# A change to a kernel

A Trainium2 kernel in raw Bass. Each change is traced through the code before it is run; then its result is given, and at the end why.

## The inputs

From the reference program:

~~~python
kernel_name = 'mk_rec_standalone_d1_rec_r8_666160'
_drawn_inputs = setup_inputs
def setup_inputs(seed: int=0):
    np.random.seed(seed)
    _w = jnp.asarray
    def _rec_inputs():
        import jax
        import jax.numpy as jnp
        _rk = jax.random.key(seed)
        r_x_ids = jax.random.randint(jax.random.fold_in(_rk, 1), (12500,), 0, 12500, jnp.int32)
        return r_x_ids
    r_x_ids = _rec_inputs()
    def _L0_rec_setup():
        import jax, jax.numpy as jnp
        import numpy as np
        N = 12500
        E = 400000
        D = 128
        NEG_SLOPE = 0.2
        def _spmm(row, col, vals, x):
            msg = vals[:, None] * x[col]
            return jax.ops.segment_sum(msg, row, num_segments=N)
        def _layer(x_prev, row, col, vals, W_a, b_a, W_b, b_b):
            h = _spmm(row, col, vals, x_prev)
            z = (h + x_prev) @ W_a.T + b_a + h * x_prev @ W_b.T + b_b
            return jnp.where(z >= 0, z, NEG_SLOPE * z)
        key = jax.random.key(seed)
        ks = jax.random.split(key, 16)
        x_ids = jnp.arange(N, dtype=jnp.int64) if jax.config.jax_enable_x64 else jnp.arange(N, dtype=jnp.int32)
        row = jax.random.randint(ks[0], (E,), 0, N)
        col = jax.random.randint(ks[1], (E,), 0, N)
        vals = jax.random.uniform(ks[2], (E,), dtype=jnp.float32)
        def xavier(k, shape):
            fan_in, fan_out = (shape[1], shape[0])
            limit = float(np.sqrt(6.0 / (fan_in + fan_out)))
            return jax.random.uniform(k, shape, jnp.float32, -limit, limit)
        emb = xavier(ks[3], (N, D))
        inp = {'x_ids': x_ids, 'row': row, 'col': col, 'vals': vals, 'emb': emb}
        names = ['W1_1', 'W1_2', 'W2_1', 'W2_2', 'W3_1', 'W3_2']
        for i, nm in enumerate(names):
            inp[nm] = xavier(ks[4 + i], (D, D))
            inp['b' + nm[1:]] = jnp.zeros((D,), jnp.float32)
        return inp
    _L0_rec_all = _L0_rec_setup()
    _L0_rec_in = {k: v for k, v in _L0_rec_all.items() if k in ('row', 'col', 'vals', 'emb', 'W1_1', 'b1_1', 'W1_2', 'b1_2', 'W2_1', 'b2_1', 'W2_2', 'b2_2', 'W3_1', 'b3_1', 'W3_2', 'b3_2')}
    del _L0_rec_all
    return {'r_x_ids': r_x_ids, 'L0_rec_row': _L0_rec_in['row'], 'L0_rec_col': _L0_rec_in['col'], 'L0_rec_vals': _L0_rec_in['vals'], 'L0_rec_emb': _L0_rec_in['emb'], 'L0_rec_W1_1': _L0_rec_in['W1_1'], 'L0_rec_b1_1': _L0_rec_in['b1_1'], 'L0_rec_W1_2': _L0_rec_in['W1_2'], 'L0_rec_b1_2': _L0_rec_in['b1_2'], 'L0_rec_W2_1': _L0_rec_in['W2_1'], 'L0_rec_b2_1': _L0_rec_in['b2_1'], 'L0_rec_W2_2': _L0_rec_in['W2_2'], 'L0_rec_b2_2': _L0_rec_in['b2_2'], 'L0_rec_W3_1': _L0_rec_in['W3_1'], 'L0_rec_b3_1': _L0_rec_in['b3_1'], 'L0_rec_W3_2': _L0_rec_in['W3_2'], 'L0_rec_b3_2': _L0_rec_in['b3_2']}
def setup_inputs(seed=0):
    import zlib
    import numpy as np
    out = dict(_drawn_inputs(seed))
    spreads = {'L0_rec_b1_1': (0.0, 0.1),
     'L0_rec_b1_2': (0.0, 0.1),
     'L0_rec_b2_1': (0.0, 0.1),
     'L0_rec_b2_2': (0.0, 0.1),
     'L0_rec_b3_1': (0.0, 2.0),
     'L0_rec_b3_2': (0.0, 2.0)}
    factors = {'L0_rec_W1_2': 64.0}
    for name, (base, spread) in spreads.items():
        noise = np.random.default_rng([zlib.crc32(name.encode()), seed]).standard_normal(out[name].shape)
        drawn = base * np.exp(spread * noise) if base else spread * noise
        out[name] = jnp.asarray(drawn.astype(out[name].dtype))
    for name, factor in factors.items():
        out[name] = (out[name] * factor).astype(out[name].dtype)
    return out
~~~

## The kernel

This version passes the check below. Parts that the changes do not touch are left out, as marked.

~~~python
from contextlib import ExitStack
import concourse.bass as bass
from concourse import mybir
F32 = mybir.dt.float32
BF16 = mybir.dt.bfloat16
I32 = mybir.dt.int32
U8 = mybir.dt.uint8
ALU = mybir.AluOpType
ACT = mybir.ActivationFunctionType
AX = mybir.AxisListType
P = 128
N = 12500
E = 400000
D = 128
LAYERS = 3
SLOPE = 0.2
DMA = 16
BLK = 125
NB = N // BLK
NBD = 112
PAIR = 2 * BLK
COLS = E // P
TILES1 = E // P + NB
TABW = -(-TILES1 // P)
LT = TABW * P
LANES = 25
WINDOWS = [COLS // LANES, TILES1 // LANES]
USED = [COLS, TILES1]
assert COLS % LANES == 0 and TILES1 % LANES == 0 and WINDOWS[0] % 2 == 1 and WINDOWS[1] % 2 == 1
WMAX = max(WINDOWS)
RUN = 8
RUNS = 5
SLOTS = RUN * RUNS
assert LANES * P + NB * 2 * (RUN - 1) <= P * SLOTS
BANKB = 20
OHW = LANES * NB
BANKW = BANKB * LANES
BANKS = NB // BANKB
BIG = 8192.0
assert P * SLOTS + 3 * P < BIG
ACTL = 19
HW = 475
HBANKS = 7
HR = 4
CH = 4
GE = P * CH
AU = 16
MR = 8
PR = 8
LEAD = 3
DP = 128
GROUPS = -(-(E // GE + NB) // DP) * DP
SLOTS2 = GROUPS * GE
GPP = GROUPS // DP
SPP = SLOTS2 // DP
assert GROUPS % DP == 0
CHUNKS = GROUPS * P
BATCH = 4
CB = 4
ABODIES = GROUPS // AU
BU = 10
TB = -(-((E + 6 * NB * NB) // CH // P + NB) // BU) * BU
BBODIES = TB // BU
TBW = -(-TB // P)
GTW = -(-GROUPS // P)
SELB = 5
AHEAD = 3
CR = 5
CQ = 2
ZC = 224
assert ABODIES * ZC >= N and ABODIES * ZC == 12544 and TB == 1000 and GROUPS % AU == 0 and AU == CB * BATCH and AU % MR == 0
UNITS = [P, GE]
DUMPS = [LT * P // RUN, SLOTS2 // RUN]
SPARE = RUNS * P
ZW = SLOTS2 * 2 // P // 4 + 32
QHI = 512.0
PHI = 32.0
DSTEPS = N // PAIR
DU = 10
XST = NB * DMA
DST = DSTEPS * DMA
ROUND = 12582912.0
def graph_layers(nc, ids, row, col, vals, emb, weights, biases, out):
    ctx = ExitStack()
    with ctx:
        def sb(name, shape, dt=F32):
            return ctx.enter_context(nc.sbuf_tensor(name, shape, dt))
        def sem(name):
            return ctx.enter_context(nc.semaphore(name))
        def dram(name, shape, dt=F32):
            return nc.dram_tensor(name, shape, dt, kind="Internal").ap()
# ... lines 92 to 95 left out
        tile_base = dram("tile_base", [P, TBW])
        slot_cols = dram("slot_cols", [SLOTS2], U8)
        messages = dram("messages", [CHUNKS + 1, CH * D + CH])
        hT = sb("hT", [P, ABODIES * ZC])
        xb = sb("xb", [BLK, NB, D])
        work = sb("work", [P, 20560])
# ... lines 102 to 135 left out
        ps = ctx.enter_context(nc.psum_tensor("ps", [P, 8, 512], F32))
# ... lines 137 to 152 left out
        ROWW = NBD * LANES
# ... lines 154 to 166 left out
        SLOTW = LANES * SLOTS
# ... lines 168 to 170 left out
        in_slot = [hT[:, IS0 + q * SLOTW:IS0 + (q + 1) * SLOTW].rearrange("p (l c) -> p l c", c=SLOTS) for q in range(2)]
        assert IS0 + 2 * SLOTW <= ABODIES * ZC
        zeros = hT[:, 12544 - 2000:12544 - 2000 + ZW]
        assert ZW <= 2000 - 1
# ... lines 175 to 178 left out
        OHR = 4
        slot_tmp = hT[0:DP, 2 * SPP:3 * SPP]
        AOH0 = 0
        col_hot = work[0:BLK, AOH0:AOH0 + OHR * GE].rearrange("c (n s) -> c n s", n=OHR)
        MSG0 = AOH0 + OHR * GE
        msg = work[:, MSG0:MSG0 + MR * GE].rearrange("p (n x) -> p n x", n=MR)
        CK0 = 0
        REC = CH * D + CH
        ck = work[:, CK0:CK0 + BU * REC].rearrange("p (n x) -> p n x", n=BU)
        assert BU * REC <= MSG0 + MR * GE
        VAL0 = MSG0 + MR * GE
        val_of = work[:, VAL0:VAL0 + GROUPS * CH]
        VN0 = VAL0 + GROUPS * CH
        val_now = work[:, VN0:VN0 + AU * CH]
        CV0 = VN0 + AU * CH
        col_row = wu[:, 4 * CV0:4 * CV0 + CB * BATCH * GE].rearrange("c (h x) -> c h x", h=CB)
        RR0 = CV0 + CB * BATCH * GE // 4
        idx = wi[:, RR0:RR0 + 2 * BU]
        base = work[:, RR0 + 2 * BU:RR0 + 4 * BU]
        TBL0 = RR0 + 4 * BU
        chunk_idx = work[:, TBL0:TBL0 + TB]
        base_of = work[:, TBL0 + TB:TBL0 + 2 * TB]
        group_at = wi[0:1, TBL0 + 2 * TB:TBL0 + 2 * TB + GROUPS]
        row_at = wi[0:1, TBL0 + 2 * TB + GROUPS:TBL0 + 3 * TB + GROUPS]
        SEL0 = TBL0 + 3 * TB + GROUPS
        sel = work[:, SEL0:SEL0 + SELB * CH * BLK].rearrange("p (n j r) -> p n j r", n=SELB, j=CH)
        slot_row = work[0:DP, SEL0:SEL0 + SPP].rearrange("p (c j) -> p c j", j=CH)
# ... lines 206 to 221 left out
        delta_t = hb[0:NBD, 2 * (TS0 + CQ * CR * P // 2):2 * (TS0 + CQ * CR * P // 2) + 2 * TB].rearrange("c (t h) -> c t h", h=2)
        assert TS0 + CQ * CR * P // 2 + TB <= ABODIES * ZC
        part = [ps[:, n % 5, (n // 5) * P:(n // 5) * P + BLK] for n in range(BU)]
        zps = [ps[:, q, 0:PAIR] for q in range(2)]
# ... lines 226 to 258 left out
        moved_ready = sem("moved_ready")
        act_copies = sem("act_copies")
        parts_link = sem("parts_link")
        parts_ready = sem("parts_ready")
# ... lines 263 to 271 left out
        slots_stored = sem("slots_stored")
        cols_stored = sem("cols_stored")
        offsets_ready = sem("offsets_ready")
        offsets_stored = sem("offsets_stored")
# ... lines 276 to 278 left out
        cstep_used = sem("cstep_used")
        col_row_in = [sem(f"col_row_in{h}") for h in range(CB)]
        vals_turned = sem("vals_turned")
        vals_kept = sem("vals_kept")
        val_now_ready = sem("val_now_ready")
        col_hot_ready = sem("col_hot_ready")
        expanded = sem("expanded")
        msg_ready = [sem(f"msg_ready{e}") for e in range(2)]
# ... lines 287 to 299 left out
        new_ready = sem("new_ready")
        new_turned = sem("new_turned")
        xb_ready = sem("xb_ready")
        CONSTS = 21
        WOFF = [0, WINDOWS[0]]
        WALL = WINDOWS[0] + WINDOWS[1]
        TURNS = [(f, g0, min(g0 + 4, TABW)) for g0 in range(0, TABW, 4) for f in range(2)]
        HCREDIT = HR
        SCREDIT = 2
        CCREDIT = CQ
        BCREDIT = 2 * BU
        ACREDIT = PR // 2
        ROFF = [[0, 0], [(WINDOWS[0] // 2 + 1) * 2 * DMA, WINDOWS[0] // 2 * 2 * DMA]]
        NAMES = "first count cursor run0 phase at n_runs start_run shift change high".split()
        def window_tab(name, W):
            k = NAMES.index(name)
            return wtab[0:NBD, k * WMAX:k * WMAX + W]
        def window_delta(W):
            at = OH0 + len(NAMES) * WMAX
            return wb[0:NBD, 2 * at:2 * at + 2 * W].rearrange("b (w h) -> b w h", h=2)
# ... lines 320 to 322 left out
        def keep_turned(eng, copy, field, *how):
            rows_ = (packed[1], value[1])[field].rearrange("p (t g) -> p g t", g=TABW)
            for m, (f, g0, g1) in enumerate(TURNS):
                if f == field:
                    eng.wait_ge(turned, m + 1)
                    copy(rows_[:, g0:g1, :], ps[:, m % 8, 0:(g1 - g0) * P].rearrange("p (g t) -> p g t", t=P),
                         *how).then_inc(turned_kept[f], 1)
        def pairs(eng, first, count, step):
            with eng.Fori(first, first + count) as i:
                for q in range(2):
                    step(i, q)
        def steps_of_dense(eng, step):
            for k in range(DU):
                step(0, k, k)
            with eng.Fori(1, DSTEPS // DU - 1) as i:
                for k in range(DU):
                    step(i, k, None)
            for k in range(DU):
                step(DSTEPS // DU - 1, k, DSTEPS - DU + k)
        def step_before(i, k):
            return (i, k - 1) if k else (i - 1, DU - 1)
        last_step = (DSTEPS // DU - 1, DU - 1)
        def columns(i, k):
            return bass.ds(i * (DU * PAIR) + k * PAIR, PAIR)
        def after(b, k):
            return b is None or b >= k
        block = ctx.enter_context(nc.Block())
        @block.gpsimd
        def _(pool):
            g = nc.gpsimd
            def fill(t, v):
                g.memset(t, v).then_inc(const_ready, 1)
            def count(t, pattern, base_=0, mul=0):
                g.iota(t, pattern=pattern, base=base_, channel_multiplier=mul,
                       allow_small_or_imprecise_dtypes=True).then_inc(const_ready, 1)
# ... lines 358 to 360 left out
            fill(pick_b[:, :], 0.0)
            pool.wait_ge(const_ready, 4)
            g.affine_select(out=before_f[:, :], in_=ones_f[:, :], compare_op=ALU.is_gt, fill=0.0,
                            base=0, pattern=[[1, P]], channel_multiplier=-1).then_inc(const_ready, 1)
# ... lines 365 to 368 left out
            fill(pick_b[:, NB - 1:NB], 1.0)
            pool.wait_ge(const_ready, 8)
            g.affine_select(out=change_f[:, :], in_=ident[:, :], compare_op=ALU.not_equal, fill=-1.0,
                            base=-1, pattern=[[1, P]], channel_multiplier=-1).then_inc(const_ready, 1)
# ... lines 373 to 382 left out
            count(back_b[:, :], [[-1, NB]], base_=NB - 1)
            count(iota_b[:, :], [[1, NB]])
            count(iota_run.rearrange("b (k p) -> b k p", k=RUNS), [[1, RUNS], [RUNS, P]])
            pool.sem_inc(hist_done, HCREDIT)
            pool.sem_inc(steps_used, SCREDIT)
            pool.sem_inc(cstep_used, CCREDIT)
            pool.sem_inc(part_ready, BCREDIT)
            pool.sem_inc(part_added, BU)
            for e in range(2):
                pool.sem_inc(msg_ready[e], ACREDIT)
            pool.sem_inc(expanded, OHR)
            pool.sem_inc(xb_ready, 1)
            def taken_up():
                pool.sem_inc(pool_groups, 1)
            pool.wait_ge(ids_ready, 1)
            taken_up()
            for k in range(NB):
                pool.indirect_dma_start(
                    out=xb[:, k, :], out_offset=None, in_=emb,
                    in_offset=bass.IndirectOffsetOnAxis(ap=ids_t[:, k:k + 1], axis=0),
                ).then_inc(x0_got, DMA)
            pool.wait_ge(zero_filled, 9 * DMA)
            def scatter(p, i, q, first):
                pool.wait_ge(stage_ready, WOFF[p] + i * 2 + (q + 1))
                if not (first and q == 0):
                    pool.wait_ge(scattered[p][1 - q], i * (RUNS * DMA) + q * (RUNS * DMA))
                taken_up()
                for k in range(RUNS):
                    pool.indirect_dma_start(
                        out=sorted_edges[p],
                        out_offset=bass.IndirectOffsetOnAxis(ap=run_idx[:, q, k:k + 1], axis=0),
                        in_=stage[:, q, k * RUN:(k + 1) * RUN, :].rearrange("p c f -> p (c f)"), in_offset=None,
                        compute_op=ALU.add,
                    ).then_inc(scattered[p][q], DMA)
            for p in range(2):
                scatter(p, 0, 0, True)
                scatter(p, 0, 1, True)
                pairs(pool, 1, WINDOWS[p] // 2 - 1, lambda i, q: scatter(p, i, q, False))
                scatter(p, WINDOWS[p] // 2, 0, False)
            with pool.Fori(0, LAYERS) as la:
                for n in range(MR):
                    pool.wait_ge(msg_stored[n], la * (GROUPS // MR * DMA) + GROUPS // MR * DMA)
                pool.wait_ge(slots_stored, DMA)
                taken_up()
                with pool.Fori(0, BBODIES // 2) as i:
                    for h in range(2):
                        pool.wait_ge(idx_ready, la * BBODIES + i * 2 + (h + 1))
                        for n in range(BU):
                            pool.wait_ge(part_ready, la * TB + i * (2 * BU) + (BCREDIT - BU + h * BU + n + 1))
                            taken_up()
                            pool.indirect_dma_start(
                                out=ck[:, n, :], out_offset=None, in_=messages,
                                in_offset=bass.IndirectOffsetOnAxis(ap=idx[:, h * BU + n:h * BU + n + 1], axis=0),
                            ).then_inc(gathered[n], DMA)
        @block.sync
        def _(sp):
            for k, src in enumerate((row, col, vals)):
                dst = (raw_row, raw_col, raw_val)[k]
                sp.dma_start(dst, src.rearrange("(p c) -> p c", p=P)).then_inc(edges_in, DMA)
            sp.dma_start(ids_c[:, :], ids.rearrange("(c r) -> c r", r=BLK)).then_inc(ids_in, DMA)
            for k, w in enumerate(weights):
                sp.dma_start(w_raw[:, k, :], w).then_inc(w_in, DMA)
            for k, b in enumerate(biases):
                sp.dma_start(bias[:, 1 + k % 2, k // 2:k // 2 + 1], b.rearrange("(d a) -> d a", a=1)).then_inc(w_in, DMA)
            sp.wait_ge(zeros_ready, 1)
            for p in range(2):
                size = (DUMPS[p] + SPARE) * RUN * 2 // P // 4
                assert size <= ZW
                to = sorted_edges[p].rearrange("(p t) c -> p (t c)", p=P)
                for k in range(4):
                    sp.dma_start(to[:, k * size:(k + 1) * size], zeros[:, 0:size]).then_inc(zero_filled, DMA)
            sp.dma_start(messages[CHUNKS:CHUNKS + 1, :], zeros[0:1, 0:REC]).then_inc(zero_filled, DMA)
            sp.wait_ge(x0_got, NB * DMA)
            for k in range(0, NB, NB // 4):
                sp.dma_start(out.rearrange("(n r) f -> r n f", r=BLK)[:, k:k + NB // 4, 0:D],
                             xb[:, k:k + NB // 4, :]).then_inc(x_stored, DMA)
            def load_rows(p, i, q, first):
                if not first:
                    sp.wait_ge(rank_ready, WOFF[p] + i * 2 + (q - 1))
                for h in range(2):
                    sp.dma_start(rows[h:h + 1, q, :].rearrange("a (b l) -> a b l", l=LANES),
                                 lane_places[h:h + 1, :, bass.ds(i * (2 * LANES) + q * LANES, LANES)]).then_inc(rows_in[q], DMA)
            for p in range(2):
                sp.wait_ge(places_ready, p + 1)
                sp.dma_start(lane_places.rearrange("h b l -> b h l")[:, :, 0:USED[p]], place_hl[:, :, 0:USED[p]]).then_inc(places_stored, DMA)
                sp.wait_ge(places_stored, (p + 1) * DMA)
                sp.wait_ge(run_tab_ready, p + 1)
                load_rows(p, 0, 0, True)
                load_rows(p, 0, 1, True)
                pairs(sp, 1, WINDOWS[p] // 2 - 1, lambda i, q: load_rows(p, i, q, False))
                load_rows(p, WINDOWS[p] // 2, 0, False)
                sp.wait_ge(scattered[p][0], (WINDOWS[p] // 2 + 1) * RUNS * DMA)
                sp.wait_ge(scattered[p][1], WINDOWS[p] // 2 * RUNS * DMA)
                if p == 0:
                    sp.dma_start(unsorted.rearrange("p g l f -> p (g l f)"),
                                 sorted_edges[0][0:DUMPS[0], :].rearrange("(p t) c -> p (t c)", p=P)).then_inc(recs_in, DMA)
                else:
                    sp.dma_start(slots_in.rearrange("p c f -> p (c f)"),
                                 sorted_edges[1][0:DUMPS[1], :].rearrange("(p t) c -> p (t c)", p=DP)).then_inc(slots_got, DMA)
            sp.wait_ge(cols_ready, 1)
            sp.dma_start(slot_cols.rearrange("(p c) -> p c", p=DP), slot_col).then_inc(cols_stored, DMA)
            sp.wait_ge(offsets_ready, 3)
            sp.dma_start(group_offsets, start_groups[:, :]).then_inc(offsets_stored, DMA)
            sp.dma_start(tile_rows, start_rows[:, :]).then_inc(offsets_stored, DMA)
            sp.dma_start(tile_base, start_base[:, :]).then_inc(offsets_stored, DMA)
            sp.wait_ge(offsets_stored, 3 * DMA)
            sp.dma_start(group_at, group_offsets.rearrange("p t -> (p t)")[0:GROUPS].rearrange("(a t) -> a t", a=1)).then_inc(offsets_in, DMA)
            sp.dma_start(row_at, tile_rows.rearrange("p t -> (p t)")[0:TB].rearrange("(a t) -> a t", a=1)).then_inc(offsets_in, DMA)
            sp.dma_start(base_of, tile_base.rearrange("p t -> (p t)")[0:TB].rearrange("(a t) -> a t", a=1).to_broadcast([P, TB])).then_inc(offsets_in, DMA)
            sp.dma_start(messages[0:CHUNKS, CH * D:REC].rearrange("(p c) j -> p c j", p=DP), slot_row).then_inc(slots_stored, DMA)
            sp.wait_ge(cols_stored, DMA)
            cols_of = slot_cols.rearrange("(n c) -> n c", c=BATCH * GE)
            new_out = out.rearrange("(n h r) (l d) -> n l r h d", h=2, r=BLK, d=D)
            with sp.Fori(0, LAYERS) as la:
                def load_cols(i, h):
                    sp.dma_start(col_row[:, h, :], cols_of[bass.ds(i * CB + h, 1), :].to_broadcast([P, BATCH * GE])).then_inc(col_row_in[h], DMA)
                def store_messages(i, last):
                    for n in range(AU):
                        sp.wait_ge(msg_ready[n % 2], la * (GROUPS // 2) + i * (AU // 2) + (ACREDIT + n // 2 + 1))
                        sp.dma_start(messages[bass.ds(i * (AU * P) + n * P, P), 0:CH * D], msg[:, n % MR, :]).then_inc(msg_stored[n % MR], DMA)
                        if n % BATCH == BATCH - 1 and not last:
                            sp.wait_ge(col_hot_ready, la * GROUPS + i * AU + (n + 1))
                            load_cols(i + 1, n // BATCH)
                for h in range(CB):
                    load_cols(0, h)
                with sp.Fori(0, ABODIES - 1) as i:
                    store_messages(i, False)
                store_messages(ABODIES - 1, True)
                with sp.Fori(0, DSTEPS // DU) as i:
                    for k in range(DU):
                        sp.wait_ge(xb_ready, la * DSTEPS + i * DU + (k + 2))
                        sp.dma_start(new_out[bass.ds(i * DU + k, 1), bass.ds(la + 1, 1), :, :, :].rearrange("a b r h d -> (a b r) h d"),
                                     xb[:, bass.ds(i * (2 * DU) + 2 * k, 2), :]).then_inc(x_stored, DMA)
            sp.wait_ge(x_stored, 4 * DMA + LAYERS * DST)
        @block.scalar
        def _(act):
            s = nc.scalar
            act.wait_ge(const_ready, CONSTS)
            def stage_window(p, i, q, first):
                if not first:
                    act.wait_ge(scattered[p][q], i * (RUNS * DMA))
                s.activation(run_idx[:, q, :], run_tab[:, :, bass.ds(i * 2 + q, 1)].rearrange("p k a -> p (k a)"), ACT.Copy)
                act.wait_ge(ordered, WOFF[p] + i * 2 + (q + 1))
                s.activation(stage[:, q, :, :], ps[:, 6 + q, 0:2 * SLOTS].rearrange("p (f c) -> p c f", f=2),
                             ACT.Copy).then_inc(stage_ready, 1)
            def find_parts(p, i, q, first):
                n = WOFF[p] + i * 2 + q
                act.wait_ge(part_found, n + 1)
                if not first:
                    act.wait_ge(ordered, n - 1)
                act.sem_inc(act_copies, 1)
                for k in range(ACTL):
                    last = s.activation(to_part[q][:, k, :], iota_p[:, :], ACT.Abs, bias=place[:, q, 2, k:k + 1], scale=-1.0)
                last.then_inc(parts_link, 1)
                act.wait_ge(parts_link, n + 1)
                s.activation(to_part[q][:, 0:ACTL, :], to_part[q][:, 0:ACTL, :], ACT.Relu, bias=1.0,
                             scale=-1.0).then_inc(parts_ready, 1)
            def both(p, i, q):
                find_parts(p, i + q, 1 - q, False)
                stage_window(p, i, q, False)
            for p in range(2):
                act.wait_ge(run_tab_ready, p + 1)
                find_parts(p, 0, 0, True)
                find_parts(p, 0, 1, True)
                stage_window(p, 0, 0, True)
                find_parts(p, 1, 0, False)
                stage_window(p, 0, 1, True)
                pairs(act, 1, WINDOWS[p] // 2 - 1, lambda i, q: both(p, i, q))
                stage_window(p, WINDOWS[p] // 2, 0, False)
                if p == 0:
                    keep_turned(act, s.activation, 1, ACT.Copy)
            act.wait_ge(vals_turned, GPP)
            for k in range(GPP):
                s.activation(val_of.rearrange("p (t k j) -> p k j t", k=GPP, j=CH)[:, k, :, :],
                             ps[:, k, 0:CH * DP].rearrange("p (j t) -> p j t", j=CH), ACT.Copy).then_inc(vals_kept, 1)
            act.wait_ge(vals_kept, GPP)
            with act.Fori(0, LAYERS) as la:
                def free_message(eng, i, n, first):
                    if n >= MR:
                        eng.wait_ge(msg_stored[n % MR], la * (GROUPS // MR * DMA) + i * (AU // MR * DMA) + (n // MR) * DMA)
                    elif not first:
                        eng.wait_ge(msg_stored[n % MR], la * (GROUPS // MR * DMA) + i * (AU // MR * DMA))
                def keep_messages(i, first):
                    act.wait_ge(msg_ready[0], la * (GROUPS // 2) + i * (AU // 2) + ACREDIT)
                    s.activation(val_now, val_of[:, bass.ds(i * (AU * CH), AU * CH)], ACT.Copy).then_inc(val_now_ready, 1)
                    act.wait_ge(val_now_ready, la * ABODIES + i + 1)
                    for n in range(0, AU, 2):
                        act.wait_ge(expanded, la * GROUPS + i * AU + (OHR + n + 1))
                        free_message(act, i, n, first)
                        for j in range(CH):
                            last = s.activation(msg[:, n % MR, j * D:(j + 1) * D], ps[:, n % PR, j * D:(j + 1) * D], ACT.Copy,
                                                scale=val_now[:, n * CH + j:n * CH + j + 1])
                        last.then_inc(msg_ready[0], 1)
                keep_messages(0, True)
                with act.Fori(1, ABODIES) as i:
                    keep_messages(i, False)
                with act.Fori(0, BBODIES // 2) as i:
                    for h in range(2):
                        act.wait_ge(part_ready, la * TB + i * (2 * BU) + (BCREDIT + (h - 1) * BU))
                        at = bass.ds(i * (2 * BU) + h * BU, BU)
                        s.activation(base[:, h * BU:(h + 1) * BU], base_of[:, at], ACT.Copy)
                        s.activation(idx[:, h * BU:(h + 1) * BU], chunk_idx[:, at], ACT.Copy).then_inc(idx_ready, 1)
                act.wait_ge(x_stored, la * DST + 4 * DMA)
                def keep_rows(i, k):
                    act.wait_ge(new_turned, la * DSTEPS + i * DU + (k + 1))
                    act.sem_inc(act_copies, 1)
                    s.activation(xb[:, bass.ds(i * (2 * DU) + 2 * k, 2), :], tps[k % 2], ACT.Copy).then_inc(xb_ready, 1)
                def add_bias(i, k, b):
                    act.wait_ge(z_ready, la * DSTEPS + i * DU + (k + 1))
                    if after(b, 2):
                        act.wait_ge(new_ready, la * DSTEPS + i * DU + (k - 1))
                    s.activation(biased[k % 2], zps[k % 2], ACT.Identity, bias=b_now[:, 0:1]).then_inc(biased_ready, 1)
                    if after(b, 1):
                        keep_rows(*step_before(i, k))
                steps_of_dense(act, add_bias)
                keep_rows(*last_step)
        @block.tensor
        def _(pe):
            t = nc.tensor
            pe.wait_ge(const_ready, CONSTS)
            pe.wait_ge(ids_float, 1)
            t.transpose(ps[0:BLK, 7, 0:NB], ids_f[:, :], ident[0:NB, 0:NB]).then_inc(ids_turned, 1)
            pe.wait_ge(w_in, 4 * LAYERS * DMA)
            for k in range(2 * LAYERS):
                last = t.transpose(ps[:, 5 + k // 4, (k % 4) * D:(k % 4 + 1) * D], w_raw[:, k, :], ident[:, :])
            last.then_inc(w_turned, 1)
            pe.wait_ge(w_ready, 1)
            asked = [0]
            def when_asked():
                asked[0] += 1
                pe.wait_ge(tab_asked, asked[0])
            def count_lanes(p):
                spans = [(c, c * HW, min((c + 1) * HW, USED[p])) for c in range(HBANKS)]
                pe.wait_ge(hot_ready, p * NB + 1)
                for c, l0, l1 in spans:
                    t.matmul(ps[0:NBD, c, 0:l1 - l0], pick_b[:, NBD:2 * NBD], hot[0][:, l0:l1], start=True, stop=True,
                             skip_group_check=True)
                with pe.Fori(0, NB // HR) as j:
                    for r in range(HR):
                        pe.wait_ge(hot_ready, j * HR + (p * NB + r + 1))
                        for c, l0, l1 in spans:
                            last = t.matmul(ps[0:NBD, c, 0:l1 - l0], pick_b[:, bass.ds(j * HR + r, NBD)], hot[r][:, l0:l1],
                                            start=False, stop=True, skip_group_check=True)
                        last.then_inc(hist_done, 1)
            def earlier(dst, src):
                return t.matmul(dst, before_f[0:NBD, 0:NBD], src, start=True, stop=True)
            def run_tables(p):
                W = WINDOWS[p]
# ... lines 631 to 638 left out
                def step(w, q):
                    pe.wait_ge(steps_ready, WOFF[p] + w + 1)
                    for k in range(RUNS):
                        last = t.matmul(ps[:, k, bass.ds(w * 2, 2)], run_step[:, q, k * P:(k + 1) * P],
                                        delta[:, bass.ds(w, 1), :].rearrange("b a h -> b (a h)"), start=True, stop=True)
                    last.then_inc(steps_used, 1)
                pairs(pe, 0, W // 2, lambda i, q: step(i * 2 + q, q))
                step(W - 1, 0)
            def rank(p, i, q, first):
                n = i * 2 + q
                pe.wait_ge(rows_in[q], i * (2 * DMA) + (ROFF[p][q] + 2 * DMA))
                pe.wait_ge(onehot_ready, n + WOFF[p] + 1)
                if not first:
                    pe.wait_ge(rank_read, n + WOFF[p])
                for k in range(BANKS):
# ... lines 654 to 659 left out
            def order(p, i, q, first):
                n = WOFF[p] + i * 2 + q
                pe.wait_ge(moved_ready, n + 1)
                pe.wait_ge(parts_ready, n + 1)
                if not first:
                    pe.wait_ge(stage_ready, n - 1)
                for k in range(LANES):
                    last = t.matmul(ps[:, 6 + q, 0:2 * SLOTS], to_part[q][:, k, :],
                                    moved[q][:, k, :, :].rearrange("p f c -> p (f c)"), start=k == 0, stop=k == LANES - 1)
                last.then_inc(ordered, 1)
            def both(p, i, q):
                rank(p, i + 1, q, False)
                order(p, i, q, False)
# ... lines 673 to 715 left out
            for k in range(GPP):
                for j in range(CH):
                    last = t.transpose(ps[:, k, j * DP:(j + 1) * DP],
                                       slots_in[:, k * GE:(k + 1) * GE, 1].rearrange("p (m j) -> p j m", j=CH)[:, j, :], ident[:, :])
                last.then_inc(vals_turned, 1)
            when_asked()
# ... lines 722 to 739 left out
            for b in range(4):
                with pe.Fori(0, TB // 4 // CR // CQ) as j:
                    for q in range(CQ):
                        pe.wait_ge(cstep_ready, j * CQ + (b * (TB // 4 // CR) + q + 1))
                        for r in range(CR):
                            n = q * CR + r
                            last = t.matmul(ps[:, b, bass.ds(j * (2 * CQ * CR) + 2 * n, 2)], chunk_step[:, q, r, :],
                                            delta_t[:, bass.ds(j * (CQ * CR) + (b * (TB // 4) + n), 1), :].rearrange("c a h -> c (a h)"),
                                            start=True, stop=True)
                        last.then_inc(cstep_used, 1)
# ... lines 750 to 752 left out
            x_flat = xb[:, :, :].rearrange("r n d -> r (n d)")
            with pe.Fori(0, LAYERS) as la:
                pe.wait_ge(xb_ready, la * DSTEPS + 1)
                pe.sem_inc(pe_layers, 1)
                with pe.Fori(0, ABODIES) as i:
                    _, offs = nc.values_load_multi_w_load_instructions(
                        group_at[0:1, bass.ds(i * AU, AU)], engines=[mybir.EngineType.PE],
                        min_val=0, max_val=(NB - 1) * D, skip_runtime_bounds_check_because="the table holds offsets of blocks")
                    for n in range(AU):
                        pe.wait_ge(col_hot_ready, la * GROUPS + i * AU + (n + 1))
                        pe.wait_ge(msg_ready[n % 2], la * (GROUPS // 2) + i * (AU // 2) + (n // 2 + 1))
                        for j in range(CH):
                            last = t.matmul(ps[:, n % PR, j * D:(j + 1) * D], col_hot[:, n % OHR, j * P:(j + 1) * P],
                                            x_flat[:, bass.ds(offs[n], D)], start=True, stop=True)
                        last.then_inc(expanded, 1)
                with pe.Fori(0, BBODIES) as i:
                    for n in range(BU):
                        pe.wait_ge(sel_ready, la * TB + i * BU + (n + 1))
# ... lines 771 to 775 left out
                def turn_in(i, k, b):
                    if after(b, 2):
                        pe.wait_ge(sum_ready, la * DSTEPS + i * DU + (k - 1))
                    for h in range(2):
                        last = t.matmul(xps[k % 2][:, h * BLK:(h + 1) * BLK],
                                        xb[:, i * (2 * DU) + 2 * k + h, :], ident[0:BLK, 0:BLK],
                                        start=True, stop=True)
                    last.then_inc(x_turned, 1)
                def turn_out(i, k, b):
                    pe.wait_ge(new_ready, la * DSTEPS + i * DU + (k + 1))
                    if after(b, 2):
                        pe.wait_ge(xb_ready, la * DSTEPS + i * DU + k)
                    for h in range(2):
                        last = t.transpose(tps[k % 2][:, h, :], newT[k % 2][:, h * BLK:(h + 1) * BLK], ident[:, :])
                    last.then_inc(new_turned, 1)
                def dense(i, k, b):
                    if b != DSTEPS - 1:
                        nxt = None if b is None else b + 1
                        turn_in(i, k + 1, nxt) if k + 1 < DU else turn_in(i + 1, 0, nxt)
                    pe.wait_ge(sum_ready, la * DSTEPS + i * DU + (k + 1))
                    if after(b, 2):
                        pe.wait_ge(biased_ready, la * DSTEPS + i * DU + (k - 1))
                    t.matmul(zps[k % 2], w_now[:, 0, :], sumT[k % 2], start=True, stop=False)
                    t.matmul(zps[k % 2], w_now[:, 1, :], prodT[k % 2], start=False, stop=True).then_inc(z_ready, 1)
                    if after(b, 1):
                        turn_out(*step_before(i, k), None if b is None else b - 1)
# ... lines 802 to 808 left out
        def _(dve):
# ... lines 810 to 812 left out
            def link(ins):
                links[0] += 1
                ins.then_inc(dve_link, 1)
                dve.wait_ge(dve_link, links[0])
            def ask():
                dve.sem_inc(tab_asked, 1)
                given[0] += 1
                dve.wait_ge(tab_given, given[0])
            def rounded(dst, src, add, mul):
                link(v.tensor_scalar(dst, src, add, mul, ALU.add, ALU.mult))
                link(v.tensor_scalar(dst, dst, ROUND, -ROUND, ALU.add, ALU.add))
            def counting(dst, value_):
                one = ones_f[0:NBD, 0:1].to_broadcast(list(dst.shape))
                link(v.tensor_tensor_scan(dst, one, one, value_, ALU.mult, ALU.add))
            v.memset(zeros, 0.0).then_inc(zeros_ready, 1)
# ... lines 828 to 847 left out
            def count_lanes(p):
                with dve.Fori(0, NB // HR) as j:
                    for r in range(HR):
                        dve.wait_ge(hist_done, j * HR + (p * NB + r + 1))
                        v.tensor_scalar(hot[r][:, 0:USED[p]], key[:, 0:USED[p]], back_b[:, bass.ds(j * HR + r, 1)], None,
                                        ALU.is_equal).then_inc(hot_ready, 1)
                dve.wait_ge(hist_done, p * NB + NB + HCREDIT)
            def keep_counts(p):
                U = USED[p]
                full = U // HW
                v.tensor_copy(lane_at[:, 0:full * HW].rearrange("b (c l) -> b c l", l=HW), ps[0:NBD, 0:full, 0:HW])
                link(v.tensor_copy(lane_at[:, full * HW:U], ps[0:NBD, full, 0:U - full * HW]))
            def run_tables(p):
                W, U, unit = WINDOWS[p], USED[p], float(UNITS[p])
                tab = lambda name: window_tab(name, W)
                one = ones_f[0:NBD, 0:1].to_broadcast([NBD, U])
                link(v.tensor_tensor_scan(lane_to[:, 0:U], one, lane_at[:, 0:U], 0.0, ALU.mult, ALU.add))
                link(v.tensor_tensor(lane_at[:, 0:U], lane_to[:, 0:U], lane_at[:, 0:U], ALU.subtract))
# ... lines 866 to 872 left out
                link(v.tensor_copy(tab("first"), first))
# ... lines 874 to 890 left out
                link(v.tensor_tensor(tab("at"), tab("at"), tab("first"), ALU.subtract))
                link(v.tensor_tensor(by_window, by_window, tab("at")[:, :, None].to_broadcast([NBD, W, LANES]), ALU.add))
                rounded(lane_to[:, 0:U], lane_at[:, 0:U], -(PHI - 1) / 2, 1.0 / PHI)
                v.tensor_scalar(place_hl[:, 0, 0:U], lane_to[:, 0:U], PHI, None, ALU.mult)
                v.scalar_tensor_tensor(place_hl[:, 1, 0:U], lane_to[:, 0:U], -PHI, lane_at[:, 0:U],
                                       ALU.mult, ALU.add).then_inc(places_ready, 1)
                def step(w, q):
                    dve.wait_ge(steps_used, WOFF[p] + w + 1)
                    v.tensor_scalar(run_step[:, q, :], iota_run, tab("start_run")[:, bass.ds(w, 1)], None,
                                    ALU.is_ge).then_inc(steps_ready, 1)
                pairs(dve, 0, W // 2, lambda i, q: step(i * 2 + q, q))
                step(W - 1, 0)
                dve.wait_ge(steps_used, WOFF[p] + W + SCREDIT)
                link(v.tensor_reduce(run_tab[:, :, 0:W], ps[:, 0:RUNS, 0:2 * W].rearrange("p k (w h) -> p k w h", h=2), AX.X, ALU.add))
                v.tensor_tensor(run_tab[:, :, 0:W], run_tab[:, :, 0:W], iota_pk[:, :, None].to_broadcast([P, RUNS, W]),
                                ALU.add).then_inc(run_tab_ready, 1)
            def one_hot(p, n, q):
                return v.tensor_tensor(oh[:, q, :].rearrange("p (b l) -> p b l", l=LANES),
                                       key[:, bass.ds(n * LANES, LANES)][:, None, :].to_broadcast([P, NB, LANES]),
                                       iota_b[:, :, None].to_broadcast([P, NB, LANES]), ALU.is_equal).then_inc(onehot_ready, 1)
            def window(p, i, q, first, more):
                w = i * 2 + q
                n = WOFF[p] + w
                at, raised, part_of, slot = [place[:, q, k, :] for k in range(4)]
                dve.wait_ge(rank_ready, n + 1)
                if not first:
                    dve.wait_ge(parts_ready, n - 1)
                v.tensor_reduce(at, ps[:, 0:BANKS, 0:BANKW].rearrange("p k (b l) -> p l k b", l=LANES), AX.XY,
# ... lines 919 to 925 left out
                if more:
                    one_hot(p, w + 2, q)
                if not first:
                    dve.wait_ge(ordered, n - 1)
                dve.wait_ge(slot_link, n + 1)
                v.tensor_tensor(in_slot[q], slot[:, :, None].to_broadcast([P, LANES, SLOTS]),
                                iota_s[:, None, :].to_broadcast([P, LANES, SLOTS]), ALU.is_equal).then_inc(in_slot_ready, 1)
                v.tensor_tensor(to_part[q][:, ACTL:LANES, :], part_of[:, ACTL:LANES][:, :, None].to_broadcast([P, LANES - ACTL, P]),
                                iota_p[:, None, :].to_broadcast([P, LANES - ACTL, P]), ALU.is_equal)
                dve.wait_ge(in_slot_ready, n + 1)
                for f, field in enumerate((packed[p], value[p])):
# ... lines 937 to 939 left out
            def sort(p):
                half = WINDOWS[p] // 2
                one_hot(p, 0, 0)
                one_hot(p, 1, 1)
                dve.wait_ge(places_stored, (p + 1) * DMA)
                window(p, 0, 0, True, True)
                window(p, 0, 1, True, True)
                pairs(dve, 1, half - 2, lambda i, q: window(p, i, q, False, True))
                window(p, half - 1, 0, False, True)
                window(p, half - 1, 1, False, False)
                window(p, half, 0, False, False)
# ... lines 951 to 958 left out
            U = TILES1
# ... lines 960 to 1005 left out
            G = pair_tab[0:NBD, :]
# ... lines 1007 to 1024 left out
            def blocks_of(iota, width, ends, dst):
                link(v.tensor_tensor(grid[:, 0:width, :], iota[:, :, None].to_broadcast([P, width, NB]),
                                     ends[:, None, :].to_broadcast([P, width, NB]), ALU.is_ge))
                link(v.tensor_reduce(dst, grid[:, 0:width, :], AX.X, ALU.add))
                link(v.tensor_scalar(dst, dst, float(NB - 1), None, ALU.min))
# ... lines 1030 to 1062 left out
            with dve.Fori(0, LAYERS) as la:
                v.tensor_copy(b_now[:, :], bias[:, 0, bass.ds(la, 1)])
                v.tensor_copy(w_now[:, :, :], w_sb[:, bass.ds(la, 1), :, :].rearrange("p a k d -> p (a k) d")).then_inc(w_now_ready, 1)
                def free_message(i, n, first):
                    if n >= MR:
                        dve.wait_ge(msg_stored[n % MR], la * (GROUPS // MR * DMA) + i * (AU // MR * DMA) + (n // MR) * DMA)
                    elif not first:
                        dve.wait_ge(msg_stored[n % MR], la * (GROUPS // MR * DMA) + i * (AU // MR * DMA))
                def make_hot(i, n):
                    if n % BATCH == 0:
                        dve.wait_ge(col_row_in[n // BATCH], la * (ABODIES * DMA) + i * DMA + DMA)
                    dve.wait_ge(expanded, la * GROUPS + i * AU + (n + 1))
                    v.tensor_scalar(col_hot[:, n % OHR, :], col_row[0:BLK, n // BATCH, n % BATCH * GE:(n % BATCH + 1) * GE],
                                    iota_c[0:BLK, :], None, ALU.is_equal).then_inc(col_hot_ready, 1)
                def expand(i, first, last_body):
                    for n in range(AU):
                        if n + LEAD < AU:
# ... lines 1080 to 1082 left out
                        if n % 2:
                            dve.wait_ge(expanded, la * GROUPS + i * AU + (OHR + n + 1))
                            free_message(i, n, first)
                            v.tensor_tensor(msg[:, n % MR, :].rearrange("p (j d) -> p j d", j=CH),
# ... lines 1087 to 1089 left out
                    v.tensor_scalar(hT[:, bass.ds(i * ZC, ZC)].rearrange("p (a z) -> p a z", a=2),
                                    iota_p[:, 0:ZC // 2][:, None, :].to_broadcast([P, 2, ZC // 2]), 0.0, None, ALU.mult).then_inc(h_zeroed, 1)
                for n in range(LEAD):
                    make_hot(0, n)
# ... lines 1094 to 1097 left out
                def select(n, at):
                    v.scalar_tensor_tensor(sel[:, n % SELB, :, :], ck[:, n, CH * D:CH * D + CH][:, :, None].to_broadcast([P, CH, BLK]),
                                           base[:, at:at + 1], iota_p[:, 0:BLK][:, None, :].to_broadcast([P, CH, BLK]),
                                           ALU.add, ALU.is_equal).then_inc(sel_ready, 1)
                def add_tiles(i, last_body):
                    _, offs = nc.values_load_multi_w_load_instructions(
                        row_at[0:1, bass.ds(i * (2 * BU), 2 * BU)], engines=[mybir.EngineType.DVE],
                        min_val=0, max_val=N - BLK, skip_runtime_bounds_check_because="the table holds offsets of blocks")
                    for n in range(2 * BU):
# ... lines 1107 to 1110 left out
                        if not (last_body and n >= 2 * BU - AHEAD):
                            m = n + AHEAD
                            dve.wait_ge(gathered[m % BU], la * (BBODIES * DMA) + i * (2 * DMA) + (m // BU + 1) * DMA)
                            select(m % BU, m % (2 * BU))
                dve.wait_ge(h_zeroed, la * ABODIES + ABODIES)
                for n in range(AHEAD):
                    dve.wait_ge(gathered[n], la * (BBODIES * DMA) + DMA)
# ... lines 1118 to 1122 left out
                def make_sum(i, k, b):
                    dve.wait_ge(x_turned, la * DSTEPS + i * DU + (k + 1))
                    if after(b, 2):
                        dve.wait_ge(z_ready, la * DSTEPS + i * DU + (k - 1))
                    v.tensor_tensor(sumT[k % 2], hT[:, columns(i, k)], xps[k % 2], ALU.add)
                    v.tensor_tensor(prodT[k % 2], hT[:, columns(i, k)], xps[k % 2], ALU.mult).then_inc(sum_ready, 1)
                def leaky(i, k, b):
                    if b != DSTEPS - 1:
                        nxt = None if b is None else b + 1
                        make_sum(i, k + 1, nxt) if k + 1 < DU else make_sum(i + 1, 0, nxt)
                    dve.wait_ge(biased_ready, la * DSTEPS + i * DU + (k + 1))
                    if after(b, 2):
                        dve.wait_ge(new_turned, la * DSTEPS + i * DU + (k - 1))
                    v.scalar_tensor_tensor(newT[k % 2], biased[k % 2], SLOPE, biased[k % 2], ALU.mult, ALU.max).then_inc(new_ready, 1)
                make_sum(0, 0, 0)
                steps_of_dense(dve, leaky)
_INS = ["r_x_ids", "L0_rec_row", "L0_rec_col", "L0_rec_vals", "L0_rec_emb"]
_LAYERS = [("L0_rec_W%d_%d" % (la, k), "L0_rec_b%d_%d" % (la, k)) for la in (1, 2, 3) for k in (1, 2)]
def kernel(**inputs):
# ... lines 1142 to 1146 left out
    for name in _INS + [n for pair in _LAYERS for n in pair]:
        a = np.ascontiguousarray(inputs[name])
        arrays["in_" + name] = a
        aps[name] = nc.dram_tensor("in_" + name, a.shape, mybir.dt.from_np(a.dtype), kind="ExternalInput").ap()
    out = nc.dram_tensor("out_x", (N, D * (LAYERS + 1)), F32, kind="ExternalOutput").ap()
# ... lines 1152 to 1155 left out
~~~

## The check

Each version is built for the chip and then run in the instruction-level simulator with its race detector on. The run must end, and the outputs must be finite and agree with the reference within bounds. A version can fail by a data race, a semaphore race, a deadlock, NaN or inf, wrong values, a read of memory that it has not written, or a refusal by the build. The simulator fills memory that was never written with NaN and refuses most reads of bytes that still belong to an earlier tile. The race detector takes semaphore waits and drains, with what follows from them, as order. Queue order serves between TensorE's matmuls and transposes, except in the row-tile case below; on another engine it does not order a compute instruction's write after an earlier compute instruction's read, whatever the distance. It also counts as data races, when nothing orders them, two engines on one PSUM bank and 32-partition quadrant, reads included; two matmuls from different row tiles of one tiling mode into one bank and quadrant; and two Pool instructions in which different Q7 cores both read or both write the same 16 partitions, the cores being counted from each operand's start partition. A wait on an engine's compute instruction covers its earlier compute instructions. Most reads of SBUF or PSUM bytes last written under another tensor's name are refused, padding included.

## Change 1, to the kernel above

~~~diff
--- before.py
+++ after.py
@@ -490,24 +490,14 @@
             sp.dma_start(row_at, tile_rows.rearrange("p t -> (p t)")[0:TB].rearrange("(a t) -> a t", a=1)).then_inc(offsets_in, DMA)
             sp.dma_start(base_of, tile_base.rearrange("p t -> (p t)")[0:TB].rearrange("(a t) -> a t", a=1).to_broadcast([P, TB])).then_inc(offsets_in, DMA)
             sp.dma_start(messages[0:CHUNKS, CH * D:REC].rearrange("(p c) j -> p c j", p=DP), slot_row).then_inc(slots_stored, DMA)
-            sp.wait_ge(cols_stored, DMA)
-            cols_of = slot_cols.rearrange("(n c) -> n c", c=BATCH * GE)
             new_out = out.rearrange("(n h r) (l d) -> n l r h d", h=2, r=BLK, d=D)
             with sp.Fori(0, LAYERS) as la:
-                def load_cols(i, h):
-                    sp.dma_start(col_row[:, h, :], cols_of[bass.ds(i * CB + h, 1), :].to_broadcast([P, BATCH * GE])).then_inc(col_row_in[h], DMA)
-                def store_messages(i, last):
+                def store_messages(i):
                     for n in range(AU):
                         sp.wait_ge(msg_ready[n % 2], la * (GROUPS // 2) + i * (AU // 2) + (ACREDIT + n // 2 + 1))
                         sp.dma_start(messages[bass.ds(i * (AU * P) + n * P, P), 0:CH * D], msg[:, n % MR, :]).then_inc(msg_stored[n % MR], DMA)
-                        if n % BATCH == BATCH - 1 and not last:
-                            sp.wait_ge(col_hot_ready, la * GROUPS + i * AU + (n + 1))
-                            load_cols(i + 1, n // BATCH)
-                for h in range(CB):
-                    load_cols(0, h)
-                with sp.Fori(0, ABODIES - 1) as i:
-                    store_messages(i, False)
-                store_messages(ABODIES - 1, True)
+                with sp.Fori(0, ABODIES) as i:
+                    store_messages(i)
                 with sp.Fori(0, DSTEPS // DU) as i:
                     for k in range(DU):
                         sp.wait_ge(xb_ready, la * DSTEPS + i * DU + (k + 2))
@@ -556,13 +546,17 @@
                 s.activation(val_of.rearrange("p (t k j) -> p k j t", k=GPP, j=CH)[:, k, :, :],
                              ps[:, k, 0:CH * DP].rearrange("p (j t) -> p j t", j=CH), ACT.Copy).then_inc(vals_kept, 1)
             act.wait_ge(vals_kept, GPP)
+            act.wait_ge(cols_stored, DMA)
+            cols_of = slot_cols.rearrange("(n c) -> n c", c=BATCH * GE)
             with act.Fori(0, LAYERS) as la:
                 def free_message(eng, i, n, first):
                     if n >= MR:
                         eng.wait_ge(msg_stored[n % MR], la * (GROUPS // MR * DMA) + i * (AU // MR * DMA) + (n // MR) * DMA)
                     elif not first:
                         eng.wait_ge(msg_stored[n % MR], la * (GROUPS // MR * DMA) + i * (AU // MR * DMA))
-                def keep_messages(i, first):
+                def load_cols(i, h):
+                    act.dma_start(col_row[:, h, :], cols_of[bass.ds(i * CB + h, 1), :].to_broadcast([P, BATCH * GE])).then_inc(col_row_in[h], DMA)
+                def keep_messages(i, first, last_body):
                     act.wait_ge(msg_ready[0], la * (GROUPS // 2) + i * (AU // 2) + ACREDIT)
                     s.activation(val_now, val_of[:, bass.ds(i * (AU * CH), AU * CH)], ACT.Copy).then_inc(val_now_ready, 1)
                     act.wait_ge(val_now_ready, la * ABODIES + i + 1)
@@ -573,9 +567,16 @@
                             last = s.activation(msg[:, n % MR, j * D:(j + 1) * D], ps[:, n % PR, j * D:(j + 1) * D], ACT.Copy,
                                                 scale=val_now[:, n * CH + j:n * CH + j + 1])
                         last.then_inc(msg_ready[0], 1)
-                keep_messages(0, True)
-                with act.Fori(1, ABODIES) as i:
-                    keep_messages(i, False)
+                        if n % BATCH == BATCH - 2 and not last_body:
+                            act.wait_ge(col_hot_ready, la * GROUPS + i * AU + (n + 2))
+                            load_cols(i + 1, n // BATCH)
+                for h in range(CB):
+                    load_cols(0, h)
+                keep_messages(0, True, False)
+                with act.Fori(1, ABODIES - 1) as i:
+                    keep_messages(i, False, False)
+                keep_messages(ABODIES - 1, False, True)
+                act.sem_inc(act_copies, 1)
                 with act.Fori(0, BBODIES // 2) as i:
                     for h in range(2):
                         act.wait_ge(part_ready, la * TB + i * (2 * BU) + (BCREDIT + (h - 1) * BU))
~~~

### Trace

1. Hunks.
 - SP: loses the wait on `cols_stored`, `cols_of`, `load_cols`, the `col_hot_ready` wait and the peeled last body. `store_messages` runs in one `Fori(0, ABODIES)`.
 - ACT prologue: gains `act.wait_ge(cols_stored, DMA)` and `cols_of`.
 - ACT layer loop: gains `load_cols` by `act.dma_start`, writing `col_row[:, h, :]` and incrementing `col_row_in[h]`.
 - `keep_messages`: after message n with `n % BATCH == BATCH - 2`, waits `col_hot_ready` and loads body i+1.
 - Callers: four loads of body 0, then bodies 0, 1..54 and 55, and an `act.sem_inc(act_copies, 1)`.

2. Loop counts. GROUPS is 781 + 100 = 881 rounded up to 896; ABODIES is 56; AU is 16. ACT visits n = 0, 2, ..., 14, and the condition holds at n = 2, 6, 10, 14, giving `n // BATCH` = 0, 1, 2, 3. Each h has 1 load at the layer start plus bodies 0..54, so 56 a layer. DVE waits for `la * (ABODIES * DMA) + i * DMA + DMA`: 16 for body 0, 464 for body 28, 896 for body 55, and 912 for body 0 of layer 1. The counts agree. The highest source row is 55 * 4 + 3 = 223, and `slot_cols` has 458752 / 2048 = 224 rows.

3. Is the wait before a reload strong enough? For h = 0, ACT waits for `la * GROUPS + i * AU + (n + 2)` = i*16 + 4, which is after the hots of groups 0 to 3, exactly the readers of `col_row[:, 0, :]`. At n = 14 it waits for i*16 + 16, after hots 12 to 15. DVE increments `col_hot_ready` on the reading `tensor_scalar` itself, so those reads are complete. DVE had waited on `col_row_in[h]` before the first of them, so the preceding DMA into the slot had landed as well. Two increments of one `col_row_in[h]` are therefore never in flight together, the hazard the Trainium skill describes on "DMA: Bandwidth & Descriptors". No write-after-read, write-after-write or semaphore ambiguity remains here.

4. Does the layer start reload too early? `load_cols(0, h)` has no wait immediately before it. In layer la+1, ACT has passed `expanded` for group 14 of body 55, and later `idx_ready` feeding work, `z_ready` and `new_turned` of the dense phase. DVE starts `make_sum` after all its hots, and `z_ready` follows `sum_ready`. ACT waits on z_ready, so every hot of layer la precedes. Closed.

5. Can the new ACT wait make a cycle? At n = 2 ACT needs hot 3. DVE makes it in `expand` trip 0 (LEAD 3), and `make_hot` asks for expanded >= i*16 + 4, which with the credit OHR = 4 needs only the previous body's groups. DVE may still be in trip 15 of the previous body: that needs group 15 and `msg_stored[7]`, which needs SP's store of group 7. ACT has issued all its messages of that body, so SP can advance.

6. At n = 6 ACT needs hot 7, made in DVE trip 4 after odd messages 1 and 3. Those need groups 1 and 3 and stores of the previous body. Hot 7 needs group 3 expanded. PE's group 3 needs no message of this body: `msg_ready[1]` >= i*8 + 2 against a credit of 4.

7. At n = 14 ACT needs hot 15, made in trip 12 after message 11. Message 11 needs `msg_stored[3]` of this body, so stores 0..3, so ACT messages 0 and 2, already done. Group 11 needs `msg_ready[1]` >= i*8 + 6, two real odd messages (1 and 3). Hot 15 needs group 11. Nothing there needs an ACT message later than 14. DVE trips 13 to 15 make hots 0 to 2 of body i+1, which need only `col_row_in[0]`, issued by ACT at n = 2. Hot 12 of this body needs the load issued at n = 14 of the body before, which ACT has already passed. No cycle.

8. Startup: ACT waits on `cols_stored` after `vals_kept`. SP issues that store after `cols_ready`, from DVE; ACT's `vals_kept` work is already finished, so DVE is not held by ACT for the values. Printed stages between there and the layers (chunk steps, SP's table stores and loads) run on PE, DVE and SP. No printed hang.

9. Removed order at startup: the first loads used to follow `offsets_ready >= 3` and `offsets_stored`; now they follow only `cols_stored` and `vals_kept`. Does anything else still use the destination? Words of `work`: MSG0 2048, VAL0 6144, VN0 9728, CV0 9792, RR0 11840. So `col_row` is words 9792 to 11840. `base_of` is 12880 to 13880, `group_at` starts at 13880, `slot_row` is 15776 to 19360: disjoint. `val_of` ends at 9728. `chunk_step` and `delta_t` sit in `hT` from TS0. `slot_tmp` is `hT`. `ck` ends at 5160, and `sel` is 15776 to 18276, so the aggregation phase does not touch it either.

10. The homes of `grid`, `pair_tab`, `slot_col` and the start tables are in left-out lines. Words 19360 to 20560 of `work` lie past `slot_row`, 1200 words, and `grid` needs at most 8 * 100 = 800, so a disjoint home exists but is not shown. This stays a residual risk: a DVE table access in words 9792 to 11840 after `cols_ready` would be unordered.

11. Other uses of the removed SP wait: reuse of `slot_col` bytes by later DVE work is still ordered, since ACT's load follows `cols_stored` and DVE waits on `col_row_in`. The DRAM read of `slot_cols` follows the full 16 of its store. SP's message stores still wait on `msg_ready[n % 2]`, which covers their own data.

12. Legality: a plain uint8 DMA from ACT is HWDGE with no cast, and the operands are those SP used. `act_copies` has no printed waiter, and an extra increment raises a count only. `keep_messages(0, True, False)` and body 55 pass Python integers through the same slices, in range.

13. Weighing: no printed fault. The riskiest access is the first `load_cols(0, h)` into `work` words 9792 to 11840, covered by `act.wait_ge(cols_stored, DMA)` and `act.wait_ge(vals_kept, GPP)` and by disjointness from every printed later table. In steady state the line `act.wait_ge(col_hot_ready, la * GROUPS + i * AU + (n + 2))` closes the reload. A pass is expected; the rank of failures would be a startup data race first.

Verdict before the run: it passes the check (chance of passing: 72 in 100).

### Result

The version passed the check. It also gave the right result on a Trainium2 chip.

## Why change 1 passed

A near version failed with a data race:

~~~text
RaceCondition: Single-core race (core 0)
WRITE(work) without proper synchronization with prior op READ(work) which is DVE instruction #6651, but this WRITE is only synchronized with DVE instructions through #6650.
Prior Instruction I-7507 : DVE TensorScalarPtr wait:S[new_turned]>=R[DVE_tmp_7472] out=[dt.float32@work_set+1500:[[20560, 128], [1, 250]]] in=[dt.float32@work_set+1000:[[20560, 128], [1, 250]], 0.2, dt.float32@work_set+1000:[[20560, 128], [1, 250]]] op0=AluOpType.mult reverse0=False op1=AluOpType.max reverse1=False apply_transpose=False is_tensor_scalar_addr=False is_scalar_tensor_tensor=True is_tensor_tensor_scan=False negate_second_output=False  update:S[new_ready]++1
[cut]
~~~

From that version to this one (the hunks that bear on the fault; one other is left out):

~~~diff
--- before.py
+++ after.py
@@ -420,15 +420,5 @@
                 pairs(pool, 1, WINDOWS[p] // 2 - 1, lambda i, q: scatter(p, i, q, False))
                 scatter(p, WINDOWS[p] // 2, 0, False)
-            pool.wait_ge(cols_stored, DMA)
-            cols_of = slot_cols.rearrange("(n c) -> n c", c=BATCH * GE)
             with pool.Fori(0, LAYERS) as la:
-                def load_cols(i, h):
-                    pool.dma_start(col_row[:, h, :], cols_of[bass.ds(i * CB + h, 1), :].to_broadcast([P, BATCH * GE])).then_inc(col_row_in[h], DMA)
-                for h in range(CB):
-                    load_cols(0, h)
-                with pool.Fori(0, ABODIES - 1) as i:
-                    for h in range(CB):
-                        pool.wait_ge(col_hot_ready, la * GROUPS + i * AU + (h + 1) * BATCH)
-                        load_cols(i + 1, h)
                 for n in range(MR):
                     pool.wait_ge(msg_stored[n], la * (GROUPS // MR * DMA) + GROUPS // MR * DMA)
@@ -563,5 +555,7 @@
                     elif not first:
                         eng.wait_ge(msg_stored[n % MR], la * (GROUPS // MR * DMA) + i * (AU // MR * DMA))
-                def keep_messages(i, first):
+                def load_cols(i, h):
+                    act.dma_start(col_row[:, h, :], cols_of[bass.ds(i * CB + h, 1), :].to_broadcast([P, BATCH * GE])).then_inc(col_row_in[h], DMA)
+                def keep_messages(i, first, last_body):
                     act.wait_ge(msg_ready[0], la * (GROUPS // 2) + i * (AU // 2) + ACREDIT)
                     s.activation(val_now, val_of[:, bass.ds(i * (AU * CH), AU * CH)], ACT.Copy).then_inc(val_now_ready, 1)
@@ -574,7 +568,14 @@
                                                 scale=val_now[:, n * CH + j:n * CH + j + 1])
                         last.then_inc(msg_ready[0], 1)
-                keep_messages(0, True)
-                with act.Fori(1, ABODIES) as i:
-                    keep_messages(i, False)
+                        if n % BATCH == BATCH - 2 and not last_body:
+                            act.wait_ge(col_hot_ready, la * GROUPS + i * AU + (n + 2))
+                            load_cols(i + 1, n // BATCH)
+                for h in range(CB):
+                    load_cols(0, h)
+                keep_messages(0, True, False)
+                with act.Fori(1, ABODIES - 1) as i:
+                    keep_messages(i, False, False)
+                keep_messages(ABODIES - 1, False, True)
+                act.sem_inc(act_copies, 1)
                 with act.Fori(0, BBODIES // 2) as i:
                     for h in range(2):
~~~

It holds because the issuer of the first column loads has finished the previous layer. `col_hot` lies in words 0 to 2047 of `work`, and the message puts the leaky step's operands there too, at +1000 and +1500. In the next layer `make_hot` writes `col_hot` on DVE. By the check's statement, DVE queue order does not put a write after an earlier read, and its `expanded` waits for n = 0 to 2 need only old groups plus the credit. The order comes through `col_row_in[0]`. ACT issues `load_cols(0, h)` after `keep_rows(*last_step)`, whose `act.wait_ge(new_turned, ...)` follows PE's `new_ready` wait, so every leaky read is done. In the passing kernel SP's `xb_ready` waits did this.

The near version issued the loads from Pool, whose waits stop at the gather phase. DVE then knew only what its last `biased_ready` wait proved, namely `make_sum` of the last step. That fits #6650, with #6651 the next-to-last leaky read of `biased`. The message cuts the writer. It is likely `make_hot` of group 1 (words 512 to 1023), the first hot to reach word 1000.

The trace in hindsight. The forecast was right. Steps 2 to 7 settle the steady state, but no step met the deciding hazard: step 4 asks only about `col_row` and names the dense waits without using them for `col_hot`. Step 13 calls the startup load riskiest; the near run points to the layer boundary.

Step 7 has one false clause: hots 0 to 2 of body i+1 "need only `col_row_in[0]`". `make_hot` also waits on `expanded`: after the credit of 4, groups of body i through 12 for hot 0 and through 14 for hot 2. No cycle follows.

Step 9's place for `chunk_step`, step 10's `grid` and step 12's `act_copies` rested on left-out lines. The run settles those doubts, step 10's race included, for the check.

To carry over. When a DMA moves to another issuing engine, list which earlier work its semaphore proved finished for its waiters, and check at each layer boundary that the new issuer's waits still cover reads of scratch that the waiter then overwrites.
